# A change to a kernel

A Trainium2 kernel in raw Bass. Each change is traced through the code before it is run; then its result is given, and at the end why.

## The inputs

From the reference program:

~~~python
kernel_name = 'mk_decoder_postln_d2_seqx_r4_54d250'
~~~

The reference program's inputs, by name, type and shape:

~~~text
x: float32 [4, 1024, 256]
ctx_768: float32 [4, 77, 192]
L0_attn_w_attn: float32 [256, 768]
L0_attn_b_attn: float32 [768]
L0_attn_la_attn: float32 [256, 16]
L0_attn_lb_attn: float32 [16, 768]
L0_attn_w_proj: float32 [256, 256]
L0_attn_b_proj: float32 [256]
L0_attn_la_proj: float32 [256, 16]
L0_attn_lb_proj: float32 [16, 256]
L0_attn_kv_scale: float32 []
L0_attn_kv_zero_point: float32 []
L0_xattn_Wq: float32 [256, 256]
L0_xattn_bq: float32 [256]
L0_xattn_Wk: float32 [192, 256]
L0_xattn_bk: float32 [256]
L0_xattn_Wv: float32 [192, 256]
L0_xattn_bv: float32 [256]
L0_xattn_Wo: float32 [256, 256]
L0_xattn_bo: float32 [256]
L0_ffn_w1: float32 [1024, 256]
L0_ffn_conv_w: float32 [1024, 1, 3]
L0_ffn_conv_b: float32 [1024]
L0_ffn_w2: float32 [256, 1024]
L1_attn_A: float32 [64]
L1_attn_B_w: float32 [64, 256]
L1_attn_B_b: float32 [64]
L1_attn_C_w: float32 [256, 64]
L1_attn_C_b: float32 [256]
L1_attn_D_w: float32 [256, 256]
L1_attn_D_b: float32 [256]
L1_xattn_Wq: float32 [256, 1024]
L1_xattn_Wk: float32 [192, 1024]
L1_xattn_Wv: float32 [192, 1024]
L1_xattn_Wo: float32 [1024, 256]
L1_xattn_bo: float32 [256]
L1_ffn_ln1_g: float32 [256]
L1_ffn_ln1_b: float32 [256]
L1_ffn_w1: float32 [1024, 256]
L1_ffn_b1: float32 [1024]
L1_ffn_ln2_g: float32 [1024]
L1_ffn_ln2_b: float32 [1024]
L1_ffn_w2: float32 [256, 1024]
L1_ffn_b2: float32 [256]
~~~

## The kernel

This version passes the check below. Parts that the changes do not touch are left out, as marked.

~~~python
from contextlib import ExitStack
import numpy as np
import concourse.bass as bass
from concourse import mybir
from concourse.alu_op_type import AluOpType as ALU
F32 = mybir.dt.float32
BF16 = mybir.dt.bfloat16
ACT = mybir.ActivationFunctionType
AX = mybir.AxisListType
B, S, D = 4, 1024, 256
P = 128
NT = B * S // P
NC = S // P
KD = D // P
H0, DH0 = 16, 16
NCTX, DC = 77, 192
# ... lines 17 to 21 left out
SC = H0 * NCTX
VR, VN = 112, SC // 112
# ... lines 24 to 30 left out
class Stage:
    def __init__(self, nc, name):
        self.nc, self.name, self.held = nc, name, []
    def sems(self, names):
        got = [self.nc.alloc_semaphore(f"{self.name}_{n}") for n in names.split()]
        self.held += got
        return got
# ... lines 38 to 43 left out
def decoder(nc, A, out):
    V, G, C, T, SP = nc.vector, nc.gpsimd, nc.scalar, nc.tensor, nc.sync
    top = ExitStack()
    def sb(ctx, name, shape, dt=F32):
        return ctx.enter_context(nc.sbuf_tensor(name, shape, dt))
    def ring(ctx, name, n, shape, dt=F32):
        return [sb(ctx, f"{name}{u}", shape, dt) for u in range(n)]
    PS = top.enter_context(nc.psum_tensor("PS", [P, 8 * BANK], F32))
    def bank(i, n=1):
        return PS[:, i * BANK:(i + n) * BANK]
    X = sb(top, "X", [P, NT, D])
# ... lines 55 to 61 left out
        at = (i % B) * S + (i // B) * P
# ... lines 63 to 71 left out
        def __init__(self, st, ctx, name, width, n=4):
# ... lines 73 to 97 left out
        def __init__(self, st, ctx, name, n=4):
# ... lines 99 to 118 left out
    st = Stage(nc, "init")
# ... lines 120 to 123 left out
        G.affine_select(out=ident[:, :], in_=ident[:, :], compare_op=ALU.not_equal, fill=1.0,
                        base=0, pattern=[[-1, P]], channel_multiplier=1).then_inc(i_ident, 1)
# ... lines 126 to 145 left out
        ctx, st = ExitStack(), Stage(nc, "qkv")
# ... lines 147 to 308 left out
    def self_attention():
        ctx, st = ExitStack(), Stage(nc, "attn")
        R, QUADS, PAIRS, BEHIND = 7, NT // 2, NT, 14
        KT, QT = ring(ctx, "KT", R, [P, S], BF16), ring(ctx, "QT", R, [P, S], BF16)
        MX, NM = ring(ctx, "MX", 2, [P, 2, 12]), ring(ctx, "NM", 2, [P, 2, 3, NC], BF16)
        nm, n1 = ring(ctx, "nm", 2, [P, 2, NC]), ring(ctx, "n1", 2, [P, 2, NC])
# ... lines 315 to 341 left out
        def sp():
            def load(i):
# ... lines 344 to 348 left out
                for e in range(2):
                    for j in range(3):
                        rows, of = slice(64 * e + 16 * j, 64 * e + 16 * j + 16), slice(r0 + 16 * e, r0 + 16 * e + 16)
# ... lines 352 to 457 left out
        def dve():
# ... lines 459 to 484 left out
            def outputs(q, half):
# ... lines 486 to 491 left out
                V.tensor_mul(rows.rearrange("p c (h d) -> p c h d", d=DH0), a4[:, :, :, 0:DH0],
                             rden[half][:, :, :].unsqueeze(3).broadcast_to([P, 4, 4, DH0])).then_inc(fin, 1)
# ... lines 494 to 504 left out
        def act():
# ... lines 506 to 514 left out
            def OT_copy(q, half):
# ... lines 516 to 518 left out
                C.copy(OT[half][:, :], bank(6 + half)).then_inc(OT_done, 1)
# ... lines 520 to 529 left out
        def pool():
# ... lines 531 to 539 left out
            G.tensor_scalar(maskk[:, :], maskf[:, :], 1.0, 0.0, ALU.mult, ALU.add).then_inc(m_made, 1)
            def negated(i):
                mx, n_, r_, out_ = MX[i % 2], nm[i % 2], n1[i % 2], NM[i % 2]
                G.wait_ge(top_done, i + 1)
                G.tensor_scalar(n_[:, :, :], mx[:, :, 0:8], -1.0, 0.0, ALU.mult, ALU.add).then_inc(neg, 1)
# ... lines 545 to 547 left out
                G.tensor_scalar(out_[:, :, 0, :], n_[:, :, :], 1.0, 0.0, ALU.mult, ALU.add).then_inc(neg, 1)
                G.wait_ge(neg, 6 * i + 2)
                G.tensor_tensor(r_[:, :, :], n_[:, :, :], out_[:, :, 0, :], ALU.subtract).then_inc(neg, 1)
                G.wait_ge(neg, 6 * i + 3)
                G.tensor_scalar(out_[:, :, 1, :], r_[:, :, :], 1.0, 0.0, ALU.mult, ALU.add).then_inc(neg, 1)
                G.wait_ge(neg, 6 * i + 4)
                G.tensor_tensor(n_[:, :, :], r_[:, :, :], out_[:, :, 1, :], ALU.subtract).then_inc(neg, 1)
                G.wait_ge(neg, 6 * i + 5)
                G.tensor_scalar(out_[:, :, 2, :], n_[:, :, :], 1.0, 0.0, ALU.mult, ALU.add).then_inc(neg, 1)
# ... lines 557 to 567 left out
    class Ternary:
# ... lines 569 to 572 left out
        def host(self, st, ctx, first, raw, rounded, behind=None):
# ... lines 574 to 576 left out
            self.w_in, self.summed, self.scaled, self.inv_done, self.low, self.high, self.wb_done, self.turned, self.copied = st.sems(
# ... lines 578 to 586 left out
        def dve(self, s):
            k = s - self.first
            if k == 0:
                V.wait_ge(self.w_in, 16)
                V.tensor_reduce(self.part[:, :], self.raw[:, :], AX.X, ALU.add, apply_absolute_value=True).then_inc(self.summed, 1)
            if k == 2:
                V.wait_ge(self.copied, 1)
                V.tensor_scalar(self.scale[:, :], self.sum[:, :], 1.0 / (self.rows * self.cols), 1e-5, ALU.mult, ALU.max).then_inc(self.scaled, 1)
                V.wait_ge(self.scaled, 1)
                V.reciprocal(self.inv[:, :], self.scale[:, :]).then_inc(self.inv_done, 1)
        def pool(self, s):
            k = s - self.first - 3
            if k in (0, 1):
                G.wait_ge(self.inv_done, 1)
                G.tensor_scalar(self.half(self.raw, k), self.half(self.raw, k), self.inv[:, :], 1.0, ALU.mult, ALU.min).then_inc(self.high, 1)
            if k in (2, 3):
                G.wait_ge(self.high, k - 1)
                G.tensor_scalar(self.half(self.raw, k - 2), self.half(self.raw, k - 2), -1.0, MAGIC, ALU.max, ALU.add).then_inc(self.low, 1)
            if k in (4, 5):
# ... lines 606 to 608 left out
                G.tensor_scalar(self.half(self.wb, k - 4), self.half(self.raw, k - 4), MAGIC, None, ALU.subtract).then_inc(self.wb_done, 1)
# ... lines 610 to 627 left out
        def act(self, s):
            k = s - self.first
            if k == 1:
                C.wait_ge(self.turned, 1)
                C.copy(self.sum[:, :], bank(3)[:, 0:1]).then_inc(self.copied, 1)
# ... lines 633 to 636 left out
    class Recurrence:
        def __init__(self, ctx):
# ... lines 639 to 644 left out
            self.fed, self.step = self.st.sems("fed step")
# ... lines 646 to 655 left out
        def host(self, st, ctx, first):
# ... lines 657 to 659 left out
            self.w_in, self.turned, self.copied = st.sems("rec_in rec_turned rec_copied")
# ... lines 661 to 675 left out
        def pe(self, s):
            k, to = s - self.first, bank(3)[:, 0:D]
# ... lines 678 to 690 left out
        def act(self, s):
            k, of = s - self.first, bank(3)[:, 0:D]
            if 0 <= k < 4:
                C.wait_ge(self.turned, k + 1)
                if k == 0:
                    C.activation(self.aexp[:, :], self.aexp[:, :], ACT.Exp)
                    C.copy(self.BwT[:, :, :], of[:, 0:P].rearrange("p (k n) -> p k n", k=KD)).then_inc(self.copied, 1)
                elif k == 1:
                    C.copy(self.CwT[:, :], of).then_inc(self.copied, 1)
                else:
                    C.copy(self.DwT[:, k - 2, :], of).then_inc(self.copied, 1)
    class Cross:
        def __init__(self, layer):
# ... lines 704 to 711 left out
            L, nblk = self.L, self.nblk
            self.bo, self.hm, self.bcol = sb(ph, L + "bo", [P, D]), sb(ph, L + "hm", [P, self.hb]), sb(ph, L + "bcol", [P, 3, nblk])
            if self.narrow:
                self.KX = sb(ph, L + "KX", [P, nblk, B, self.wdt])
                self.VB = sb(ph, L + "VB", [VR, len(self.meets), B, P])
# ... lines 717 to 737 left out
        def keys(self):
            L, nblk, hb, wdt, dh, narrow = self.L, self.nblk, self.hb, self.wdt, self.dh, self.narrow
            inner, hm, bcol, ctxT, kT = self.inner, self.hm, self.bcol, self.ctxT, self.kT
            st, pre = Stage(nc, L + "keys"), ExitStack()
            ctx_s, wk = sb(pre, L + "ctx", [NCTX, B, DC]), sb(pre, L + "wk", [P, 2, inner])
# ... lines 743 to 748 left out
            ctx_in, w_in, k_in = st.sems("ctx_in w_in k_in")
            zeroed, hm_step, turned, ctxT_done, proj, proj_done = st.sems("zeroed hm turned ctxT proj proj_done")
            wq_tr, wqT0, wqT1, kx_done, m_mm, m_copy0, m_copy1 = st.sems("wq_tr wqT0 wqT1 kx m_mm m_copy0 m_copy1")
# ... lines 752 to 772 left out
            def pe():
# ... lines 774 to 786 left out
                if not narrow:
                    T.wait_ge(proj_done, nblk)
# ... lines 789 to 808 left out
            def dve():
# ... lines 810 to 812 left out
                for j in range(nblk):
                    V.wait_ge(proj, j + 1)
                    V.tensor_scalar(kT[:, j, :], bank(j)[:, 0:B * NCTX], bcol[:, 1, j:j + 1],
                                    float(dh) ** -0.5, ALU.add, ALU.mult).then_inc(proj_done, 1)
                V.wait_ge(proj_done, nblk)
# ... lines 818 to 821 left out
                else:
                    self.expand(KXs[0][:, :, :], 0, 0, nblk).then_inc(kx_done, 1)
# ... lines 824 to 827 left out
                    for b in range(B):
                        if b + 1 < B:
                            if b >= 1:
                                V.wait_ge(m_mm, 2 * b)
                            self.expand(KXs[(b + 1) % 2][:, :, :], b + 1, 0, nblk).then_inc(kx_done, 1)
# ... lines 833 to 836 left out
            def act():
                for k, n in cw:
                    C.wait_ge(turned, 1)
                    C.copy(ctxT[0:n, k, :], bank(k)[0:n, 0:B * NCTX]).then_inc(ctxT_done, 1)
# ... lines 841 to 848 left out
        def values(self):
            L, nblk, wdt, narrow, inner, meets, ctxT, kT, wo = (
                self.L, self.nblk, self.wdt, self.narrow, self.inner, self.meets, self.ctxT, self.kT, self.wo)
# ... lines 852 to 855 left out
            for h in range(2):
                mine = [(n, i, j) for n, (i, j) in enumerate(meets) if 6 * h <= i < 6 * h + 6]
                j0, k = mine[0][2], mine[-1][2] + 1 - mine[0][2]
                halves.append((mine, j0, k, sb(pre, f"{L}VX{h}", [P, k * (k + 1) * wdt])))
            v_in, zeroed, proj, proj_done, vx_done, v_mm, v_copy0, v_copy1 = st.sems(
# ... lines 861 to 864 left out
            def pe():
                T.wait_ge(v_in, 32)
                for j in range(nblk):
                    for k, n in cw:
                        last = T.matmul(bank(j)[:, 0:B * NCTX], wv[0:n, k, j * P:(j + 1) * P], ctxT[0:n, k, :],
                                        start=k == 0, stop=k == 1)
                    last.then_inc(proj, 1)
                T.wait_ge(proj_done, nblk)
                for b in range(B):
                    for h in range(2):
                        mine, j0, k, vx = halves[h]
                        VX3 = vx[:, 0:k * k * wdt].rearrange("p (j n) -> p j n", n=k * wdt)
                        T.wait_ge(vx_done, 2 * b + h + 1)
                        if b >= 1:
                            T.wait_ge((v_copy0, v_copy1)[h], b)
                        if narrow:
                            for at, (n, i, j) in enumerate(mine):
                                col = 4 * h * BANK + at * P
                                last = T.transpose(PS[0:VR, col:col + P],
                                                   VX3[:, j - j0, i * VR - j0 * wdt:(i + 1) * VR - j0 * wdt], ident[:, :])
                        else:
                            for i in sorted({i for _, i, _ in mine}):
                                js = [j for _, a, j in mine if a == i]
                                col = 4 * h * BANK + (i - 6 * h) * D
                                for j in js:
                                    last = T.matmul(PS[0:VR, col:col + D],
                                                    VX3[:, j - j0, i * VR - j0 * wdt:(i + 1) * VR - j0 * wdt], wo[:, j, :],
                                                    start=j == js[0], stop=j == js[-1])
                        last.then_inc(v_mm, 1)
            def collect(copy, b, h):
                mine = halves[h][0]
                first, n, w_ = (mine[0][0], len(mine), P) if narrow else (6 * h, min(6, VN - 6 * h), D)
                dst = self.VB if narrow else self.VW
                return copy(dst[:, first:first + n, b, :],
                            PS[0:VR, 4 * h * BANK:4 * h * BANK + n * w_].rearrange("p (a b) -> p a b", b=w_))
            def dve():
# ... lines 901 to 904 left out
                for j in range(nblk):
                    V.wait_ge(proj, j + 1)
                    V.tensor_scalar(kT[:, j, :], bank(j)[:, 0:B * NCTX], self.bcol[:, 2, j:j + 1], None, ALU.add).then_inc(proj_done, 1)
                V.wait_ge(proj_done, nblk)
                for b in range(B):
                    for h in range(2):
# ... lines 911 to 913 left out
                        blocks = vx[:, :].rearrange("p (j n) -> p j n", n=(k + 1) * wdt)[:, :, 0:wdt]
                        self.expand(blocks, b, j0, j0 + k).then_inc(vx_done, 1)
# ... lines 916 to 920 left out
            def act():
                if narrow:
                    for b in range(B):
                        C.wait_ge(v_mm, 2 * b + 2)
                        collect(C.copy, b, 1).then_inc(v_copy1, 1)
# ... lines 926 to 932 left out
    class PairedCross:
        PLACE = {0: 0, 1: 1, 6: 2, 2: 3, 3: 4, 7: 5, 4: 6, 5: 7}
        def __init__(self):
            self.ctx = ph = ExitStack()
            self.L, self.nblk, self.wdt = "L0_xattn_", KD, 2 * NCTX
            self.pairs = [(q, g) for q in range(KD) for g in range(4)]
            self.start = {pair: self.PLACE[4 * pair[0] + pair[1]] * self.wdt for pair in self.pairs}
            self.meets = [(i, q, g) for g in range(4) for q in range(KD) for i in range(VN)
                          if self.start[q, g] < (i + 1) * VR and self.start[q, g] + self.wdt > i * VR]
# ... lines 942 to 948 stand in the diff
            st, pre = Stage(nc, L + "pre"), ExitStack()
            ctx_s, ctxT = sb(pre, L + "ctx", [NCTX, B, DC]), sb(pre, L + "ctxT", [P, 2, B * NCTX])
            wk, wv = sb(pre, L + "wk", [P, 2, D]), sb(pre, L + "wv", [P, 2, D])
            kT, vT = sb(pre, L + "kT", [P, KD, B * NCTX]), sb(pre, L + "vT", [P, KD, B * NCTX])
            hm, two, four = sb(pre, L + "hm", [P, 8]), sb(pre, L + "two", [P, 2]), sb(pre, L + "four", [P, 4])
            VX = ring(pre, L + "VX", 2, [P, KD, VR + wdt + VR])
            cw, TURNED = ((0, P), (1, DC - P)), ((0, 1, 6, 7), (2, 3, 4, 5))
            ctx_in, k_in, v_in, w_in, hm_step, of_done, turned, ctxT_done = st.sems("ctx_in k_in v_in w_in hm of turned ctxT")
            k_proj, k_done, v_proj, v_done, zeroed, vx_done, v_tr, v_copy = st.sems("k_proj k_done v_proj v_done zeroed vx v_tr v_copy")
            def sp():
# ... lines 959 to 963 left out
                with nc.allow_non_contiguous_dma("three bias vectors"):
                    for i, n in enumerate(("bq", "bk", "bv")):
# ... lines 966 to 978 left out
            def pe():
                T.wait_ge(ctx_in, 16)
                for k, n in cw:
                    for b in range(B):
                        last = T.transpose(bank(k)[0:n, b * NCTX:(b + 1) * NCTX], ctx_s[:, b, k * P:k * P + n],
                                           ident[0:NCTX, 0:NCTX])
                last.then_inc(turned, 1)
                T.wait_ge(ctxT_done, 2)
                for w_, landed_, b0, done in ((wv, v_in, 4, v_proj), (wk, k_in, 2, k_proj)):
                    T.wait_ge(landed_, 32)
                    for j in range(KD):
                        for k, n in cw:
# ... lines 991 to 997 stand in the diff
                    if b >= 2:
                        T.wait_ge(v_copy, 4 * (b - 1))
                    for k in range(5):
                        for g in range(4):
                            if k < len(self.of_g[g]):
                                i, q, _ = meets[self.of_g[g][k]]
                                rows, c0 = slice(32 * g, 32 * g + 32), VR + i * VR - self.start[q, g]
                                last = T.transpose(bank(TURNED[b % 2][g])[0:VR, 32 * k:32 * k + 32], VX[b % 2][rows, q, c0:c0 + VR],
                                                   ident[rows, rows])
                                if k == len(self.of_g[g]) - 1:
                                    last.then_inc(v_tr, 1)
            def apart(dst, src, b, of, n):
                return V.tensor_mul(dst.rearrange("p q (e k) -> p q e k", e=n),
                                    src[:, :, b * NCTX:(b + 1) * NCTX].unsqueeze(2).broadcast_to([P, KD, n, NCTX]),
                                    of[:, :].unsqueeze(1).unsqueeze(3).broadcast_to([P, KD, n, NCTX]))
            def dve():
                for u in range(2):
                    V.memset(VX[u][:, :, :], 0.0).then_inc(zeroed, 1)
                V.wait_ge(hm_step, 3)
                V.tensor_reduce(two[:, :], hm[:, :].rearrange("p (g e) -> p e g", e=2), AX.X, ALU.add).then_inc(of_done, 1)
                V.tensor_reduce(four[:, :], hm[:, :].rearrange("p (g e) -> p e g", e=4), AX.X, ALU.add).then_inc(of_done, 1)
                V.wait_ge(w_in, 96)
                for j in range(KD):
                    V.wait_ge(v_proj, j + 1)
                    V.tensor_scalar(vT[:, j, :], bank(4 + j)[:, 0:B * NCTX], bcol[:, 2, j:j + 1], None, ALU.add).then_inc(v_done, 1)
                V.wait_ge(zeroed, 2)
                V.wait_ge(of_done, 2)
                V.wait_ge(v_done, KD)
                for b in range(2):
                    apart(VX[b][:, :, VR:VR + wdt], vT, b, two, 2).then_inc(vx_done, 1)
                for j in range(KD):
                    V.wait_ge(k_proj, j + 1)
                    V.tensor_scalar(kT[:, j, :], bank(2 + j)[:, 0:B * NCTX], bcol[:, 1, j:j + 1], 0.25, ALU.add, ALU.mult).then_inc(k_done, 1)
                V.wait_ge(k_done, KD)
                for b in range(2, B):
# ... lines 1033 to 1045 stand in the diff
                        C.copy(VB[:, n0:n0 + n, b, :], bank(TURNED[b % 2][g])[0:VR, 0:32 * n].rearrange("p (n d) -> p n d", d=32)).then_inc(v_copy, 1)
            sp()
            pool()
            pe()
            dve()
            act()
            st.end()
            pre.close()
    def cross_layer0(XQ, RS, w1, w2, R):
        x = PairedCross()
        x.prepare()
        ctx, st = x.ctx, Stage(nc, "cross0")
        nblk, bo, bcol = x.nblk, x.bo, x.bcol
# ... lines 1059 to 1072 stand in the diff
        LAST = NT + 9
        raw, rounded = sb(ctx, "f_raw", [P, KH * D]), sb(ctx, "f_rounded", [P, KH * D], BF16)
        w1.host(st, ctx, 2, raw, rounded)
        w2.host(st, ctx, 17, raw, rounded, w1)
        R.host(st, ctx, 32)
        def by_head(a):
            return a.rearrange("p (h k) -> p h k", h=H0)
        def over_keys(a):
            return a[:, :].unsqueeze(2).broadcast_to([P, H0, NCTX])
        def on(i):
            return 0 <= i < NT
# ... lines 1084 to 1093 left out
        def pe():
            tb = bank(3)[:, D:2 * D].bitcast(BF16)
            for j in range(LAST + 1):
                e, c, sc, f, o, p = j - 9, j - 1, j - 4, j - 3, j - 6, j - 5
                if on(e):
                    T.wait_ge(e_xq, e + 1)
                    T.wait_ge(d_qT, min(f, NT))
# ... lines 1101 to 1105 left out
                if on(c):
# ... lines 1107 to 1110 left out
                    transposes(X[:, c, :], bank(7), KD).then_inc(c_tr, 1)
                if on(sc):
                    T.wait_ge(d_qT, sc + 1)
                    if sc >= 1:
                        T.wait_ge(d_clip, sc)
                    for at, k0, n, q, g in SCORES:
# ... lines 1117 to 1119 left out
                        last = T.matmul(PS[:, at:at + n], qT[sc % 2][rows, q * P:(q + 1) * P], x.KX[rows, q, sc % B, k0:k0 + n],
# ... lines 1121 to 1123 left out
                    last.then_inc(d_sc, 1)
                if e >= 0:
                    T.wait_ge(e_rsb, min(e + 1, NT))
                if f >= 1:
                    T.wait_ge(d_qT, min(f, NT))
# ... lines 1129 to 1139 left out
                if on(f):
                    T.wait_ge(c_xn, f + 1)
                    if f >= 1:
                        T.wait_ge(d_qT, f)
                    if e >= 0:
                        T.wait_ge(e_rsb, e + 1)
                    transposes(X[:, f, :], bank(3), KD).then_inc(d_tr, 1)
                if on(o):
                    T.wait_ge(d_pT, o + 1)
                    if on(c):
                        T.wait_ge(c_y, c + 1)
                    else:
                        T.wait_ge(d_y, o)
                    for q in range(nblk):
                        of_g = [[(n, i) for n, (i, *pair) in enumerate(x.meets) if pair == [q, g]] for g in range(4)]
                        for k in range(3):
# ... lines 1156 to 1163 stand in the diff
                    for q in range(nblk):
                        for k in range(KD):
                            last = T.matmul(bank(3)[:, q * P:(q + 1) * P], x.wq[:, k, q * P:(q + 1) * P],
                                            xT[f % 2][:, k * P:(k + 1) * P], start=k == 0, stop=k == KD - 1)
                    last.then_inc(d_q, 1)
                if on(o):
                    T.wait_ge(d_aT, o + 1)
                    for q in range(nblk):
# ... lines 1172 to 1178 stand in the diff
                        last = T.transpose(PS[0:VR, 4 * BANK + i * P:4 * BANK + (i + 1) * P], s[p % 4][:, i * VR:(i + 1) * VR], ident[:, :])
                    last.then_inc(d_ptr, 1)
        def dve():
# ... lines 1182 to 1193 stand in the diff
                        V.wait_ge(d_ptr, sc - 3)
                    V.tensor_scalar(s[sc % 4][:, 0:924].rearrange("p (a n) -> p a n", a=2), bank(0, 2).rearrange("p (a n) -> p a n", a=2)[:, :, 0:462],
                                    1e4, -1e4, ALU.min, ALU.max)
                    V.tensor_scalar(s[sc % 4][:, 924:SC], bank(2)[:, 0:308], 1e4, -1e4, ALU.min, ALU.max).then_inc(d_clip, 1)
                if on(c):
                    V.wait_ge(c_mm, c + 1)
                    V.wait_ge(c_xb, c + 1)
                    V.tensor_add(cx[c % 2][:, :], bank(7)[:, 0:D], cx[c % 2][:, :]).then_inc(c_y, 1)
# ... lines 1202 to 1209 stand in the diff
                    nC.dve_moments(c)
                if on(q):
                    V.wait_ge(d_xn, q + 1)
                    qE.dve_max(q, X[:, q, :])
# ... lines 1214 to 1219 stand in the diff
                    if q >= 2:
                        V.wait_ge(e_tr, q - 1)
                        V.wait_ge(e_bc, q - 1)
                    qE.dve_round(q, eq[q % 2][:, :], et[q % 2][:, :]).then_inc(e_xq, 1)
                    V.tensor_copy(dsc[q % 2][:, :], qE.amax[q % 4][:, :].broadcast_to([P, P])).then_inc(e_ds, 1)
                if on(o):
                    V.wait_ge(d_mm, o + 1)
                    V.wait_ge(d_xb, o + 1)
# ... lines 1228 to 1231 left out
                    nD.dve_apply(o, X[:, o, :], xb[o % 4][:, :]).then_inc(d_xn, 1)
# ... lines 1233 to 1235 left out
        def act():
            tb = bank(3)[:, D:2 * D].bitcast(BF16)
            for j in range(LAST + 1):
                e, c, sc, f, o, p = j - 9, j - 1, j - 4, j - 3, j - 6, j - 5
                if on(e):
                    at = (e // B) * P + 1
                    C.wait_ge(e_bc, e + 1)
                    C.copy(XQ[:, :, e % B, at:at + P], tb[:, 0:D].rearrange("p (k n) -> p k n", k=KD)).then_inc(e_xqT, 1)
                    C.copy(RS[:, e % B, at:at + P], bank(3)[:, 0:P]).then_inc(e_rsb, 1)
                if on(c):
                    C.wait_ge(c_tr, c + 1)
                    C.copy(oT[c % 2][:, :], bank(7)[:, 0:D]).then_inc(c_oT, 1)
                w1.act(j)
                w2.act(j)
                R.act(j)
# ... lines 1251 to 1259 stand in the diff
                        C.wait_ge(d_sc, f - 1)
                    for q in range(nblk):
                        last = C.activation(qT[f % 2][:, q * P:(q + 1) * P], bank(3)[:, q * P:(q + 1) * P], ACT.Identity,
                                            bias=bcol[:, 0, q:q + 1], scale=1.0)
                    last.then_inc(d_qT, 1)
                if on(sc):
                    C.wait_ge(d_sub, sc + 1)
                    C.activation(s[sc % 4][:, :], s[sc % 4][:, :], ACT.Exp).then_inc(d_exp, 1)
                if on(p):
                    C.wait_ge(d_ptr, p + 1)
                    if p >= 2:
                        C.wait_ge(d_o, p - 1)
# ... lines 1272 to 1281 stand in the diff
                if on(c):
                    nC.pool_rstd(c)
                if on(f):
                    G.wait_ge(c_xn, f + 1)
# ... lines 1286 to 1291 stand in the diff
                w2.pool(j)
        sp()
        pe()
        dve()
        act()
        pool()
        st.end()
        ctx.close()
    def ffn0_and_recurrence(R, XQ, RS, w1, w2):
        ctx, st = ExitStack(), Stage(nc, "ffn0")
        cw, cb = sb(ctx, "f_cw", [P, KH, 3]), sb(ctx, "f_cb", [P, KH])
        HW = P + 2
        h, c0, g = ring(ctx, "f_h", 3, [P, KH, HW]), ring(ctx, "f_c0", 2, [P, KH, P]), ring(ctx, "f_g", 2, [P, KH, P])
        tmp, hq, hqT = ring(ctx, "f_tmp", 2, [P, HID]), ring(ctx, "f_hq", 2, [P, HID], BF16), ring(ctx, "f_hqT", 2, [P, HID], BF16)
        y, xT, ds = ring(ctx, "f_y", 2, [P, D]), ring(ctx, "f_xT", 2, [P, D]), ring(ctx, "f_ds", 4, [P, 1])
        conv_in, conv_ready, f_mm, f_h, f_cm, f_cC, f_cL, f_cR, f_silu = st.sems(
            "conv_in conv_ready mm h cm cC cL cR silu")
        f_gtr, f_hq, f_ds, f_hqtr, f_hqT, f_mm2, f_y, f_xn, f_xtr, f_xT, f_bmm = st.sems(
            "gtr hq ds hqtr hqT mm2 y xn xtr xT bmm")
        qF, nF = Quant(st, ctx, "qF"), Norm(st, ctx, "nF", D)
        def on(i):
            return 0 <= i < NT
# ... lines 1314 to 1319 left out
        def pe():
            for j in range(NT + 4):
# ... lines 1322 to 1348 left out
                if on(d):
# ... lines 1350 to 1352 left out
                    transposes(X[:, d, :], bank(3), KD).then_inc(f_xtr, 1)
# ... lines 1354 to 1358 left out
        def dve():
            V.wait_ge(conv_in, 32)
            V.tensor_scalar(cw[:, :, :], cw[:, :, :], w1.scale[:, :], None, ALU.mult).then_inc(conv_ready, 1)
            V.wait_ge(conv_ready, 1)
            def tap(i, k, src, dst):
                for q in range(KH):
                    last = V.scalar_tensor_tensor(dst[i % 2][:, q, :], h[i % 3][:, q, k:k + P], cw[:, q, k:k + 1],
                                                  src[i % 2][:, q, :], ALU.mult, ALU.add)
                return last
            for j in range(NT + 4):
# ... lines 1369 to 1382 left out
                if on(d):
                    V.wait_ge(f_mm2, d + 1)
                    V.scalar_tensor_tensor(y[d % 2][:, :], bank(7)[:, 0:D], ds[d % 4][:, :], X[:, d, :], ALU.mult, ALU.add).then_inc(f_y, 1)
# ... lines 1386 to 1397 left out
                if on(d):
                    nF.dve_apply(d, X[:, d, :], y[d % 2][:, :]).then_inc(f_xn, 1)
# ... lines 1400 to 1417 left out
                if on(d):
                    V.wait_ge(f_bmm, d + 1)
                    V.tensor_scalar(R.BU[rows(d), (d % B) // 2, (d // B) * P:(d // B) * P + P], bank(3)[rows(d), D:D + P],
                                    R.bb[rows(d), :], None, ALU.add).then_inc(R.fed, 1)
                if on(c):
                    V.tensor_scalar(ds[c % 4][:, :], qF.amax[c % 4][:, :], w2.scale[:, :], None, ALU.mult).then_inc(f_ds, 1)
# ... lines 1424 to 1433 left out
        def pool():
            for j in range(NT + 4):
                m, d = j - 1, j - 4
                if on(m):
# ... lines 1438 to 1442 left out
                    G.tensor_tensor(c0[m % 2][:, :, :], h[m % 3][:, :, 1:P + 1], cw[:, :, 1:2].broadcast_to([P, KH, P]), ALU.mult).then_inc(f_cm, 1)
                    G.wait_ge(f_cm, m + 1)
                    G.tensor_tensor(c0[m % 2][:, :, :], c0[m % 2][:, :, :], cb[:, :].unsqueeze(2).broadcast_to([P, KH, P]), ALU.add).then_inc(f_cC, 1)
# ... lines 1446 to 1454 left out
    def cross_layer1(R, w1, w2):
        x = Cross(1)
        x.prepare(R.act_states)
        ctx, st = x.ctx, Stage(nc, "cross1")
# ... lines 1459 to 1461 left out
        mx, den = ring(ctx, "l_mx", 4, [P, H0]), ring(ctx, "l_den", 4, [P, H0])
        pT = ring(ctx, "l_pT", 2, [VR, VN * P])
        i_tr, i_xT, i_mm, i_xb, i_y, i_xn = st.sems("i_tr i_xT i_mm i_xb i_y i_xn")
        d_tr, d_xT, d_xb, d_sc, d_mx, d_sub, d_exp, d_den, d_rden, d_p, d_ptr, d_pT, d_mm, d_y, d_xn = st.sems(
# ... lines 1466 to 1471 left out
        def by_head(a):
            return a.rearrange("p (h k) -> p h k", h=H0)
        def over_keys(a):
            return a[:, :].unsqueeze(2).broadcast_to([P, H0, NCTX])
        def on(i):
            return 0 <= i < NT
# ... lines 1478 to 1480 left out
        def pe():
            for j in range(LAST + 1):
                c, sc, f, o, p = j - 1, j - 4, j - 3, j - 6, j - 5
                if on(c):
# ... lines 1485 to 1488 left out
                    transposes(X[:, c, :], bank(7), KD).then_inc(i_tr, 1)
                if on(sc):
                    T.wait_ge(d_xT, sc + 1)
                    if sc >= 1:
                        T.wait_ge(d_sub, sc)
# ... lines 1494 to 1498 left out
                    last.then_inc(d_sc, 1)
# ... lines 1500 to 1509 left out
                if on(f):
                    T.wait_ge(i_xn, f + 1)
                    if f >= 1:
                        T.wait_ge(d_xT, f)
                    transposes(X[:, f, :], bank(3), KD).then_inc(d_tr, 1)
                if on(o):
                    T.wait_ge(d_pT, o + 1)
# ... lines 1517 to 1524 left out
                if f >= 0:
                    T.wait_ge(d_xT, min(f + 1, NT))
                w1.pe(j)
                w2.pe(j)
                if on(p):
                    T.wait_ge(d_p, p + 1)
                    if p >= 1:
                        T.wait_ge(d_pT, p)
                    for i in range(VN):
                        last = T.transpose(PS[0:VR, 4 * BANK + i * P:4 * BANK + (i + 1) * P], s[p % 4][:, i * VR:(i + 1) * VR], ident[:, :])
                    last.then_inc(d_ptr, 1)
        def dve():
            for j in range(LAST + 1):
                p, sc, c, o = j - 5, j - 4, j - 1, j - 6
                if on(p):
                    V.wait_ge(d_exp, p + 1)
                    V.tensor_reduce(den[p % 4][:, :], by_head(s[p % 4][:, :]), AX.X, ALU.add).then_inc(d_den, 1)
                    V.wait_ge(d_den, p + 1)
                    V.reciprocal(den[p % 4][:, :], den[p % 4][:, :]).then_inc(d_rden, 1)
# ... lines 1544 to 1547 left out
                if on(sc):
                    V.wait_ge(d_sc, sc + 1)
                    V.tensor_reduce(mx[sc % 4][:, :], by_head(PS[:, 0:SC]), AX.X, ALU.max).then_inc(d_mx, 1)
                    V.wait_ge(d_mx, sc + 1)
                    if sc >= 4:
                        V.wait_ge(d_ptr, sc - 3)
                    V.tensor_sub(by_head(s[sc % 4][:, :]), by_head(PS[:, 0:SC]), over_keys(mx[sc % 4])).then_inc(d_sub, 1)
                if on(c):
# ... lines 1556 to 1558 left out
                    nI.dve_apply(c, X[:, c, :], ib[c % 2][:, :]).then_inc(i_xn, 1)
                if on(o):
                    V.wait_ge(d_mm, o + 1)
                    V.wait_ge(d_xb, o + 1)
# ... lines 1563 to 1566 left out
                    nD.dve_apply(o, X[:, o, :], xb[o % 4][:, :]).then_inc(d_xn, 1)
                w1.dve(j)
                w2.dve(j)
        def act():
            for j in range(LAST + 1):
                c, sc, f, p = j - 1, j - 4, j - 3, j - 5
                R.act_states(3)
                if on(c):
                    C.wait_ge(i_tr, c + 1)
                    C.copy(iT[c % 2][:, :], bank(7)[:, 0:D]).then_inc(i_xT, 1)
                R.act_states(5)
                if on(f):
                    C.wait_ge(d_tr, f + 1)
                    if f >= 2:
                        C.wait_ge(d_sc, f - 1)
                    C.copy(xT[f % 2][:, :], bank(3)[:, 0:D]).then_inc(d_xT, 1)
                R.act_states(3)
                if on(sc):
                    C.wait_ge(d_sub, sc + 1)
                    C.activation(s[sc % 4][:, :], s[sc % 4][:, :], ACT.Exp).then_inc(d_exp, 1)
# ... lines 1587 to 1589 left out
                if on(p):
                    C.wait_ge(d_ptr, p + 1)
                    if p >= 2:
                        C.wait_ge(d_mm, p - 1)
                    C.copy(pT[p % 2][:, :], PS[0:VR, 4 * BANK:4 * BANK + VN * P]).then_inc(d_pT, 1)
        def pool():
            for j in range(LAST + 1):
                p, c, a, f, o = j - 5, j - 1, j, j - 3, j - 6
                if on(p):
                    G.wait_ge(d_rden, p + 1)
                    G.tensor_tensor(by_head(s[p % 4][:, :]), by_head(s[p % 4][:, :]), over_keys(den[p % 4]), ALU.mult).then_inc(d_p, 1)
                if on(c):
                    nI.pool_rstd(c)
                if on(a):
                    if a >= 2:
                        G.wait_ge(i_xn, a - 1)
                    G.tensor_tensor(ib[a % 2][:, :], X[:, a, :], R.cd[:, :], ALU.add).then_inc(i_xb, 1)
                if on(f):
# ... lines 1608 to 1610 left out
                    G.tensor_tensor(xb[f % 4][:, :], X[:, f, :], bo[:, :], ALU.add).then_inc(d_xb, 1)
# ... lines 1612 to 1623 left out
    def ffn1(w1, w2):
        ctx, st = ExitStack(), Stage(nc, "ffn1")
# ... lines 1626 to 1635 left out
        vec_in, consts, j_ln, j_lg, j_lb, j_xb, j_ds, j_tr, j_xqT, j_mm, j_h, j_gelu = st.sems(
            "vec_in consts ln lg lb xb ds tr xqT mm h gelu")
        j_l2g, j_l2b, j_t2, j_ds2, j_hqtr, j_hqT, j_mm2, n_y, n_xn = st.sems(
# ... lines 1639 to 1642 left out
        def on(i):
            return 0 <= i < NT
# ... lines 1645 to 1681 left out
        def dve():
# ... lines 1683 to 1685 left out
            for j in range(NT + 6):
                a, b, c, d, e = j, j - 1, j - 2, j - 4, j - 5
                if on(d):
# ... lines 1689 to 1692 left out
                    V.tensor_scalar(ds2[d % 4][:, :], q2.amax[d % 4][:, :], w2.scale[:, :], None, ALU.mult).then_inc(j_ds2, 1)
                if on(e):
# ... lines 1695 to 1697 left out
                    V.scalar_tensor_tensor(y[e % 2][:, :], bank(7)[:, 0:D], ds2[e % 4][:, :], xb[e % 6][:, :], ALU.mult, ALU.add).then_inc(n_y, 1)
# ... lines 1699 to 1708 left out
                if on(b):
# ... lines 1710 to 1713 left out
                    V.tensor_scalar(ds[b % 4][:, :], q1.amax[b % 4][:, :], w1.scale[:, :], None, ALU.mult).then_inc(j_ds, 1)
                if on(c):
# ... lines 1716 to 1721 left out
                    V.scalar_tensor_tensor(hn[c % 3][:, :], h[c % 3][:, :], n2.mv[c % 4][:, 0:1], g2_[:, :], ALU.subtract, ALU.mult).then_inc(j_l2g, 1)
# ... lines 1723 to 1725 left out
                if on(c):
                    V.wait_ge(n2.rstd_done, c + 1)
                    V.wait_ge(j_l2g, c + 1)
                    V.scalar_tensor_tensor(hn[c % 3][:, :], hn[c % 3][:, :], n2.rs[c % 4][:, :], b2_[:, :], ALU.mult, ALU.add).then_inc(j_l2b, 1)
                if on(b):
                    V.wait_ge(j_mm, b + 1)
                    V.wait_ge(j_ds, b + 1)
                    V.scalar_tensor_tensor(h[b % 3][:, :], bank(1 + 2 * (b % 2), 2), ds[b % 4][:, :], bh[:, :], ALU.mult, ALU.add).then_inc(j_h, 1)
# ... lines 1734 to 1737 left out
                if on(a):
                    if a >= 4:
                        V.wait_ge(q1.scaled_done, a - 3)
                    n1.dve_apply(a, l1[a % 4][:, :], X[:, a, :]).then_inc(j_ln, 1)
# ... lines 1742 to 1828 left out
~~~

## The check

Each version is built for the chip and then run in the instruction-level simulator with its race detector on. The run must end, and the outputs must be finite and agree with the reference within bounds. A version can fail by a data race, a semaphore race, a deadlock, NaN or inf, wrong values, a read of memory that it has not written, or a refusal by the build. The simulator fills memory that was never written with NaN and refuses most reads of bytes that still belong to an earlier tile.

## Change 1, to the kernel above

~~~diff
--- before.py
+++ after.py
@@ -942,7 +942,7 @@
             self.of_g = [[n for n, m in enumerate(self.meets) if m[2] == g] for g in range(4)]
             L, nm = self.L, len(self.meets)
             self.bo, self.bcol = sb(ph, L + "bo", [P, D]), sb(ph, L + "bcol", [P, 3, KD])
-            self.KX, self.VB = sb(ph, L + "KX", [P, KD, B, 4 * NCTX]), sb(ph, L + "VB", [VR, nm, B, 32])
+            self.KX, self.VB = sb(ph, L + "KX", [P, KD, B, 4 * NCTX]), sb(ph, L + "VB", [VR, nm, B + 1, 32])
             self.wq, self.wo = sb(ph, L + "wq", [P, KD, D]), sb(ph, L + "wo", [P, KD, D])
         def prepare(self):
             L, wdt, bcol, KX, VB, meets = self.L, self.wdt, self.bcol, self.KX, self.VB, self.meets
@@ -991,7 +991,7 @@
                             last = T.matmul(bank(b0 + j)[:, 0:B * NCTX], w_[0:n, k, j * P:(j + 1) * P], ctxT[0:n, k, :],
                                             start=k == 0, stop=k == 1)
                         last.then_inc(done, 1)
-                for b in range(B):
+                for b in range(B + 1):
                     T.wait_ge(vx_done, b + 1)
                     if b == 1:
                         T.wait_ge(k_done, KD)
@@ -1033,13 +1033,16 @@
                     apart(KX[:, :, b - 2, :], kT, b - 2, four, 4)
                     V.wait_ge(v_tr, 4 * (b - 1))
                     apart(VX[b % 2][:, :, VR:VR + wdt], vT, b, two, 2).then_inc(vx_done, 1)
+                V.wait_ge(v_tr, 4 * 3)
+                V.tensor_copy(VX[0][:, :, VR:VR + wdt].rearrange("p q (e k) -> p q e k", e=2),
+                              two[:, :].unsqueeze(1).unsqueeze(3).broadcast_to([P, KD, 2, NCTX])).then_inc(vx_done, 1)
                 for b in range(2, B):
                     apart(KX[:, :, b, :], kT, b, four, 4)
             def act():
                 for k, n in cw:
                     C.wait_ge(turned, 1)
                     C.copy(ctxT[0:n, k, :], bank(k)[0:n, 0:B * NCTX]).then_inc(ctxT_done, 1)
-                for b in range(B):
+                for b in range(B + 1):
                     C.wait_ge(v_tr, 4 * (b + 1))
                     for g in range(4):
                         n0, n = self.of_g[g][0], len(self.of_g[g])
@@ -1059,14 +1062,14 @@
         cx, oT = ring(ctx, "cx", 2, [P, D]), ring(ctx, "c_oT", 2, [P, D])
         xT, qT, aT = ring(ctx, "d_xT", 2, [P, D]), ring(ctx, "d_qT", 2, [P, D]), ring(ctx, "d_aT", 2, [P, D])
         xb, s = ring(ctx, "d_xb", 4, [P, D]), ring(ctx, "d_s", 4, [P, SC])
-        mx, den = ring(ctx, "d_mx", 4, [P, H0]), ring(ctx, "d_den", 4, [P, H0])
+        mx = ring(ctx, "d_mx", 4, [P, H0])
         pT = ring(ctx, "d_pT", 2, [VR, VN * P])
         et, eq, dsc = ring(ctx, "e_t", 2, [P, D]), ring(ctx, "e_xq", 2, [P, D], BF16), ring(ctx, "e_dsc", 2, [P, P])
         d_first, = st.sems("d_first")
         x_in = st.slots("x_in", 2)
         c_tr, c_oT, c_mm, c_xb, c_y, c_xn = st.sems("c_tr c_oT c_mm c_xb c_y c_xn")
-        d_tr, d_xT, d_q, d_qT, d_xb, d_sc, d_clip, d_mx, d_sub, d_exp, d_den, d_rden, d_p, d_ptr, d_pT = st.sems(
-            "d_tr d_xT d_q d_qT d_xb d_sc d_clip d_mx d_sub d_exp d_den d_rden d_p d_ptr d_pT")
+        d_tr, d_xT, d_q, d_qT, d_xb, d_sc, d_clip, d_mx, d_sub, d_exp, d_ptr, d_pT = st.sems(
+            "d_tr d_xT d_q d_qT d_xb d_sc d_clip d_mx d_sub d_exp d_ptr d_pT")
         d_o, d_aT, d_mm, d_y, d_xn = st.sems("d_o d_aT d_mm d_y d_xn")
         e_xq, e_ds, e_tr, e_bc, e_xqT, e_rsb, e_zero = st.sems("e_xq e_ds e_tr e_bc e_xqT e_rsb e_zero")
         nC, nD, qE = Norm(st, ctx, "nC", D), Norm(st, ctx, "nD", D), Quant(st, ctx, "qE")
@@ -1156,8 +1159,9 @@
                             for g in range(4):
                                 if k < len(of_g[g]):
                                     n, i = of_g[g][k]
-                                    last = T.matmul(bank(7)[32 * g:32 * g + 32, q * P:(q + 1) * P], x.VB[:, n, o % B, :],
-                                                    pT[o % 2][:, i * P:(i + 1) * P], start=k == 0, stop=k == len(of_g[g]) - 1)
+                                    for to, of in ((q * P, o % B), (D + q * P, B)):
+                                        last = T.matmul(bank(7)[32 * g:32 * g + 32, to:to + P], x.VB[:, n, of, :],
+                                                        pT[o % 2][:, i * P:(i + 1) * P], start=k == 0, stop=k == len(of_g[g]) - 1)
                     last.then_inc(d_o, 1)
                 if on(f):
                     T.wait_ge(d_xT, f + 1)
@@ -1172,7 +1176,7 @@
                         last = T.matmul(bank(7)[:, 0:D], aT[o % 2][:, q * P:(q + 1) * P], x.wo[:, q, :], start=q == 0, stop=q == nblk - 1)
                     last.then_inc(d_mm, 1)
                 if on(p):
-                    T.wait_ge(d_p, p + 1)
+                    T.wait_ge(d_exp, p + 1)
                     if p >= 1:
                         T.wait_ge(d_pT, p)
                     for i in range(VN):
@@ -1182,12 +1186,7 @@
             V.memset(XQ[:, :, :, 0:W:W - 1], 0.0)
             V.memset(RS[:, :, 0:W:W - 1], 0.0)
             for j in range(LAST + 1):
-                p, sc, c, q, o = j - 5, j - 4, j - 1, j - 8, j - 6
-                if on(p):
-                    V.wait_ge(d_exp, p + 1)
-                    V.tensor_reduce(den[p % 4][:, :], by_head(s[p % 4][:, :]), AX.X, ALU.add).then_inc(d_den, 1)
-                    V.wait_ge(d_den, p + 1)
-                    V.reciprocal(den[p % 4][:, :], den[p % 4][:, :]).then_inc(d_rden, 1)
+                sc, c, q, o = j - 4, j - 1, j - 8, j - 6
                 if on(sc):
                     V.wait_ge(d_sc, sc + 1)
                     if sc >= 4:
@@ -1202,8 +1201,6 @@
                 if on(sc):
                     V.wait_ge(d_clip, sc + 1)
                     V.tensor_reduce(mx[sc % 4][:, :], by_head(s[sc % 4][:, :]), AX.X, ALU.max).then_inc(d_mx, 1)
-                    V.wait_ge(d_mx, sc + 1)
-                    V.tensor_sub(by_head(s[sc % 4][:, :]), by_head(s[sc % 4][:, :]), over_keys(mx[sc % 4])).then_inc(d_sub, 1)
                 if on(c):
                     V.wait_ge(c_y, c + 1)
                     nC.dve_stats(c, cx[c % 2])
@@ -1214,6 +1211,9 @@
                     qE.dve_level(q)
                 if on(c):
                     nC.dve_apply(c, X[:, c, :], cx[c % 2][:, :]).then_inc(c_xn, 1)
+                if on(o):
+                    V.wait_ge(d_o, o + 1)
+                    V.tensor_tensor(aT[o % 2][:, :], bank(7)[:, 0:D], bank(7)[:, D:2 * D], ALU.divide).then_inc(d_aT, 1)
                 if on(q):
                     qE.dve_inverse(q)
                     qE.dve_scale(q, et[q % 2][:, :], X[:, q, :])
@@ -1251,9 +1251,6 @@
                 if on(f):
                     C.wait_ge(d_tr, f + 1)
                     C.copy(xT[f % 2][:, :], bank(3)[:, 0:D]).then_inc(d_xT, 1)
-                if on(o):
-                    C.wait_ge(d_o, o + 1)
-                    C.copy(aT[o % 2][:, :], bank(7)[:, 0:D]).then_inc(d_aT, 1)
                 if on(f):
                     C.wait_ge(d_q, f + 1)
                     if f >= 2:
@@ -1272,10 +1269,7 @@
                     C.copy(pT[p % 2][:, :], PS[0:VR, 4 * BANK:4 * BANK + VN * P]).then_inc(d_pT, 1)
         def pool():
             for j in range(LAST + 1):
-                p, c, a, f, o = j - 5, j - 1, j, j - 3, j - 6
-                if on(p):
-                    G.wait_ge(d_rden, p + 1)
-                    G.tensor_tensor(by_head(s[p % 4][:, :]), by_head(s[p % 4][:, :]), over_keys(den[p % 4]), ALU.mult).then_inc(d_p, 1)
+                sc, c, a, f, o = j - 4, j - 1, j, j - 3, j - 6
                 if on(a):
                     G.wait_ge(x_in[a % 2], landed(a, 2))
                     G.tensor_tensor(cx[a % 2][:, :], cx[a % 2][:, :], bp[:, :], ALU.add).then_inc(c_xb, 1)
@@ -1286,6 +1280,9 @@
                     if f >= 4:
                         G.wait_ge(d_xn, f - 3)
                     G.tensor_tensor(xb[f % 4][:, :], X[:, f, :], bo[:, :], ALU.add).then_inc(d_xb, 1)
+                if on(sc):
+                    G.wait_ge(d_mx, sc + 1)
+                    G.tensor_tensor(by_head(s[sc % 4][:, :]), by_head(s[sc % 4][:, :]), over_keys(mx[sc % 4]), ALU.subtract).then_inc(d_sub, 1)
                 if on(o):
                     nD.pool_rstd(o)
                 w1.pool(j)
~~~

### Trace

1. Hunks in order.
 - VB grows from B to B+1 slots.
 - The PE `prepare` loop runs B+1 trips.
 - DVE adds `V.wait_ge(v_tr, 4 * 3)` and a `tensor_copy` of `two` into VX[0], making `vx_done` 5. The ACT loop runs B+1 trips.
 - `den`, `d_den`, `d_rden` and `d_p` go.
 - The `d_o` matmuls gain a second target, `(D + q * P, B)`, in bank 7.
 - PE waits `d_exp` instead of `d_p`.
 - DVE loses the sum and reciprocal.
 - DVE loses the subtraction, which goes to Pool.
 - DVE gains an ALU.divide from bank 7 into aT.
 - ACT loses its aT copy.
 - Pool loses the multiplication.
 - Pool gains the subtraction behind `d_mx`.

2. VB size. The starts are 154·PLACE, with 11 blocks of 112 columns. None of the seven interior boundaries 154, 308, ..., 1078 is a multiple of 112, so `meets` has 11 + 7 = 18 entries. VB grows by 18·32·4 = 2304 bytes per partition. The removed `den` ring gives back 4·64 = 256 bytes in a later scope. The total cannot be formed because other allocations are left out.

3. The extra `prepare` trip. Is VX[0] overwritten while PE still reads batch 2? PE increments `v_tr` once per g, four times per batch, so batches 0, 1 and 2 end at 12. The new DVE wait is for 12, and VX[0] was last used by batch 2, so it is free. PE trip b=4 waits `vx_done` 5, which is the new copy's increment, after 2 + 2 earlier ones. It also waits `v_copy` 4·3 = 12, which frees banks TURNED[0] = (0,1,6,7) from batch 2. ACT waits `v_tr` 20 = 4·5 and writes VB[..., 4, :], inside B+1 = 5. The counts close.

4. Contents of the new slot. `apart` multiplies values by `two` on the (q, e, k) layout. The new copy writes `two` itself, broadcast on the same layout, and the zero padding beside it stays from the memset. `two` was finished before: `V.wait_ge(of_done, 2)` stands earlier on DVE. After the transpose, VB slot 4 holds ones exactly where a head's key meets its 16 rows. A product with pT therefore gives each head's exponent sum on its own 16 partitions, and the idea of the denominator holds.

5. Subtraction on Pool. For sc=0, j=4: DVE increments `d_clip`, waits for it, reduces into mx[0], increments `d_mx` to 1. Pool waits for `d_mx` 1, subtracts in place, `d_sub` 1; ACT waits `d_sub` 1 and exponentiates. Pool touches only SBUF. Is mx[0] rewritten early at sc=4? DVE waits `d_ptr` 1 before that clip; PE's transposes for tile 0 follow `d_exp` 1, which follows `d_sub` 1. This closes both the mx and s reuse, in the last trip too (sc=31 waits `d_ptr` 28).

6. Could the new order deadlock? At j, DVE issues the maximum before `nC.dve_apply`, and Pool issues `nC.pool_rstd(c)` before its `d_mx` wait. DVE's visible steps towards the maximum need PE's `d_sc`, which PE issues early in j, and also PE's `c_mm` and Pool's `c_xb` of c and, from sc=4, PE's `d_ptr` sc-3. Later DVE waits `d_o` of o=j-6; PE's visible conditions for that are `d_pT` o+1, from ACT at j-1, and `c_y` of c, already issued by DVE. PE's `d_exp` p+1 at j also comes from ACT at j-1. No cycle shows in the printed lines. Some waits inside the norm helpers are left out.

7. aT and bank 7. aT[o%2] is rewritten at o; DVE had waited `d_mm` o-1 in the previous trip, which is after PE read aT for o-2. PE's next write to bank 7 for o waits `d_aT` o+1, so the divide's read is ordered before it. The upper half, columns 256..511, was not written by the visible bank-7 code before, and the bank has 512 fp32 columns, so the target fits.

8. Operands of the divide. Both tensor inputs are `bank(7)`, in PSUM. The Trainium skill (PSUM page) says a VectorE instruction may take at most one tensor input from PSUM, the second being read as zeros with no error reported. On the chip this would divide by zero. Whether the builder refuses it or the simulator models it is not shown. This is a possible fault of class H or E.

9. Accumulation in bank 7. Per q, the loops run k outer, g next, and now the pair (`q * P`, `D + q * P`) innermost, with `start=k == 0` on both. In one quadrant g with q=0:
 - k=0: a start matmul writes columns 0..127 and sets their bits. A start matmul on columns 256..383 follows.
 - k=1: a matmul without start on columns 0..127, then one on 256..383.
 Does the second start matter to the first group? The Trainium skill (PSUM page) states that `first_mm` clears the written bits of the whole 2 KiB bank over the quadrants written, not just its own columns. So the second start at k=0 clears the bits of columns 0..127. At k=1 the first group finds clear bits and overwrites, losing the k=0 part.

10. Does every pair have k=1? Width 154 exceeds a block of 112, so each pair meets at least two blocks. For q=0, g=0 (start 0): blocks 0 and 1. Block 0 holds keys 0..111 of 154, which is all 77 keys of the first head and 35 of the second. After k=1 only columns 112..153 remain, so the first head's numerator is zero. The denominator group at D is the last start in its quadrant: its bits stay set, so its k=1 product adds, and the sum is complete. Numerator and denominator disagree. With three blocks only k=0 is lost, since k=1 sets the bits again and k=2 adds.

11. Was this present before? Before the change each quadrant had one open group at a time: q ran outside k, and the four g lie in different 32-partition quadrants, whose bits are independent. The next q's start cleared bits only of a finished group, whose data stays. The innermost loop over targets is therefore what creates two open groups. It happens for every tile, q and g, on any schedule, because PE's writes land in issue order.

12. Size of the error. Whole heads of the layer-0 cross attention become zero or partial, feeding `wo`, the residual and the norm, then every later layer. The numbers stay finite because the denominator is a sum of exponentials with the row maximum subtracted, at least 1.

13. Weighing. By the PSUM page the lost first partial product is certain, raises no error by itself, and gives finite wrong values. The two PSUM inputs might be refused at build or yield inf, which would come first if enforced. Races and deadlock closed on the printed lines. The forecast is wrong values, from the interleaved start flags in bank 7.

Verdict before the run: it gives wrong values (chance of passing: 4 in 100).

### Result

The version was refused by the build.

~~~text
AssertionError: tensor_tensor: in0 and in1 cannot both be in PSUM; an instruction reads at most one non-scalar input from PSUM (copy one to SBUF first)
  line 1823, in kernel: decoder(nc, aps, out)
  line 1794, in decoder: cross_layer0(XQ, RS, f1, f2, R)
  line 1292, in cross_layer0: dve()
  line 1216, in dve: V.tensor_tensor(aT[o % 2][:, :], bank(7)[:, 0:D], bank(7)[:, D:2 * D], ALU.divide).then_inc(d_aT, 1)
~~~

## Trying a fix

Step 8 found this: in0 and in1 of the assertion are `bank(7)[:, 0:D]` and `bank(7)[:, D:2 * D]` of the added ALU.divide. One must reach SBUF first. Step 9's fault stands behind it: each numerator group must finish before the denominator's start in its quadrant.

~~~diff
--- before.py
+++ after.py
@@ -1069,6 +1069,6 @@
         x_in = st.slots("x_in", 2)
         c_tr, c_oT, c_mm, c_xb, c_y, c_xn = st.sems("c_tr c_oT c_mm c_xb c_y c_xn")
-        d_tr, d_xT, d_q, d_qT, d_xb, d_sc, d_clip, d_mx, d_sub, d_exp, d_ptr, d_pT = st.sems(
-            "d_tr d_xT d_q d_qT d_xb d_sc d_clip d_mx d_sub d_exp d_ptr d_pT")
+        d_tr, d_xT, d_q, d_qT, d_xb, d_sc, d_clip, d_mx, d_sub, d_exp, d_rden, d_ptr, d_pT = st.sems(
+            "d_tr d_xT d_q d_qT d_xb d_sc d_clip d_mx d_sub d_exp d_rden d_ptr d_pT")
         d_o, d_aT, d_mm, d_y, d_xn = st.sems("d_o d_aT d_mm d_y d_xn")
         e_xq, e_ds, e_tr, e_bc, e_xqT, e_rsb, e_zero = st.sems("e_xq e_ds e_tr e_bc e_xqT e_rsb e_zero")
@@ -1156,9 +1156,9 @@
                     for q in range(nblk):
                         of_g = [[(n, i) for n, (i, *pair) in enumerate(x.meets) if pair == [q, g]] for g in range(4)]
-                        for k in range(3):
-                            for g in range(4):
-                                if k < len(of_g[g]):
-                                    n, i = of_g[g][k]
-                                    for to, of in ((q * P, o % B), (D + q * P, B)):
+                        for to, of in ((q * P, o % B), (D + q * P, B)):
+                            for k in range(3):
+                                for g in range(4):
+                                    if k < len(of_g[g]):
+                                        n, i = of_g[g][k]
                                         last = T.matmul(bank(7)[32 * g:32 * g + 32, to:to + P], x.VB[:, n, of, :],
                                                         pT[o % 2][:, i * P:(i + 1) * P], start=k == 0, stop=k == len(of_g[g]) - 1)
@@ -1214,5 +1214,7 @@
                 if on(o):
                     V.wait_ge(d_o, o + 1)
-                    V.tensor_tensor(aT[o % 2][:, :], bank(7)[:, 0:D], bank(7)[:, D:2 * D], ALU.divide).then_inc(d_aT, 1)
+                    V.reciprocal(aT[o % 2][:, :], bank(7)[:, D:2 * D]).then_inc(d_rden, 1)
+                    V.wait_ge(d_rden, o + 1)
+                    V.tensor_mul(aT[o % 2][:, :], bank(7)[:, 0:D], aT[o % 2][:, :]).then_inc(d_aT, 1)
                 if on(q):
                     qE.dve_inverse(q)
~~~

The reciprocal reads one PSUM input and writes `aT`; the multiplication, behind `d_rden`, takes one input from PSUM and one from SBUF. With the target loop outside k, each quadrant has one open group, and a later start clears only bits of finished sums. One semaphore returns where three went, and no buffer is added. `aT` reuse stays behind `d_mm`. What remains is a deadlock through left-out helper waits or a fault in the ones slot. Chance of passing: 84 in 100.

The patched version passed the check.

The run confirms that the reciprocal and product build and that the outputs agree with the reference; it was not run on a chip. The patch cures the refusal and keeps the deferred normalisation. It gives up the single divide for two instructions with a wait between them. The moved target loop was never run apart from the other hunks, so its need rests on step 9. The forecast's deadlock risk through helper waits was a guess at left-out lines.

## Why change 1 failed

The deciding rule is the message's own, and the Trainium skill's PSUM page gives the same limit for VectorE: at most one tensor input of an instruction may come from PSUM. Before the change, `C.copy` took the one PSUM operand to `aT`, and the division's work was done on exponentials in SBUF.

The second rule, from the same page, is that a start clears the written bits of its whole bank over the quadrants written. It would follow only once the operands are legal, and no run shows it alone.

On a chip. The build refuses this version, so no program exists and nothing reaches a chip.

The trace in hindsight. Step 8 found the deciding operands and cited the rule, but left "Whether the builder refuses it or the simulator models it is not shown". Step 13 then chose the accumulation fault for the forecast, though it noted that the operands would come first if enforced. The check's text lists a refusal by the build among the ways to fail, and a build precedes any run. Two slices of `PS` in one `V.tensor_tensor`, against a limit stated for the engine, should therefore have come first.

Steps 9 to 11 describe a second fault. By the PSUM page the second `start` clears the bits of the open numerator group, and the patched version does not have that order, since for each q it finishes the numerator matmuls before the denominator's begin.

Step 10's remark that the start at D is the last in its quadrant holds only until the next q; by then that sum is complete, so the conclusion stands. Step 7 gives the previous trip's wait as `d_mm` o-1; by `V.wait_ge(d_mm, o + 1)` that trip waits for o, which orders more, so its conclusion on aT stands too.

To carry over. When a change adds or alters a VectorE instruction that reads PSUM, count its tensor inputs that lie there; two are refused by the build, and that precedes any fault in values.
